# A change to a kernel

A Trainium2 kernel in raw Bass. Each change is traced through the code before it is run; then its result is given, and at the end why.

## The inputs

From the reference program:

~~~python
kernel_name = 'mk_adaln_d2_jaxref_r8_5ba522'
~~~

The reference program's inputs, by name, type and shape:

~~~text
L0_attn_x: float32 [2, 1024, 128]
L0_attn_w_qkv: float32 [384, 128]
L0_attn_b_qkv: float32 [384]
L0_attn_w_lepe: float32 [128, 1, 3]
L0_attn_b_lepe: float32 [128]
L0_ffn_wqkv: float32 [2, 128, 1536]
L0_ffn_q_scale: float32 [2, 64]
L0_ffn_k_scale: float32 [2, 64]
L0_ffn_wo: float32 [2, 512, 128]
L0_ffn_ln_g: float32 [2, 128]
L0_ffn_ln_b: float32 [2, 128]
L0_ffn_w1: float32 [2, 128, 682]
L0_ffn_b1: float32 [2, 682]
L0_ffn_w2: float32 [2, 341, 128]
L0_ffn_b2: float32 [2, 128]
L0_c: float32 [2, 128]
L0_wmod: float32 [128, 768]
L1_attn_Wq: float32 [128, 128]
L1_attn_bq: float32 [128]
L1_attn_Wk: float32 [128, 128]
L1_attn_bk: float32 [128]
L1_attn_Wv: float32 [128, 128]
L1_attn_bv: float32 [128]
L1_attn_gamma: float32 [128]
L1_attn_beta: float32 [128]
L1_ffn_Wg: float32 [4, 128, 4]
L1_ffn_bg: float32 [4, 4]
L1_ffn_W1: float32 [4, 128, 512]
L1_ffn_b1: float32 [4, 512]
L1_ffn_W2: float32 [4, 512, 128]
L1_ffn_b2: float32 [4, 128]
L1_c: float32 [2, 128]
L1_wmod: float32 [128, 768]
~~~

## The kernel

This version passes the check below. Parts that the changes do not touch are left out, as marked.

~~~python
from contextlib import ExitStack, contextmanager
import numpy as np
import concourse.bass as bass
import concourse.mybir as mybir
F32 = mybir.dt.float32
BF16 = mybir.dt.bfloat16
F32R = mybir.dt.float32r
ALU = mybir.AluOpType
ACT = mybir.ActivationFunctionType
AX = mybir.AxisListType
P = 128
BATCH, SEQ, DIM = 2, 1024, 128
TOK = BATCH * SEQ
CHUNK = 512
CHUNKS = TOK // CHUNK
TILES = TOK // P
SEQ_TILES = SEQ // P
EPS = 1e-5
HEADS, HEAD_DIM = 16, 8
GROUP = 4
GROUPS = HEADS // GROUP
# ... lines 22 to 26 left out
RING = 3
DEPTH, W_HEADS, W_DIM, WINDOW, HID = 2, 8, 64, 64, 341
# ... lines 29 to 32 left out
MASKED = -1e37
# ... lines 34 to 44 left out
def shape_constants():
# ... lines 46 to 48 left out
    c["ones_mean"] = np.full((P, P), 1.0 / P, f)
# ... lines 50 to 60 left out
    half = np.arange(0, HEAD_DIM, 2, dtype=f)
    div = np.exp(half * f(-np.log(10000.0) / HEAD_DIM)).astype(f)
# ... lines 63 to 67 left out
    half = np.arange(0, W_DIM, 2, dtype=f)
    inv = (f(1.0) / f(10000.0) ** (half / f(W_DIM))).astype(f)
    t = np.arange(SEQ, dtype=f)
    freqs = t[:, None] * inv[None, :]
    base = ((half + f(0.4 * W_DIM)) / f(1.4 * W_DIM)).astype(f)
    power = (t - SEQ // 2) / f(WINDOW // 2)
    scale = (base[None, :] ** power[:, None]).astype(f)
# ... lines 75 to 78 left out
    c["xpos"] = np.stack([(cos * scale).T[i], (sin * scale).T[i] * sign,
                          (cos / scale).T[i], (sin / scale).T[i] * sign], 1).astype(f)
    q, j = np.arange(P)[:, None], np.arange(KEYS)[None, :]
    band = np.where((j >= q) & (j <= q + WINDOW), 0.0, MASKED).astype(f)
    first = np.where(j < WINDOW, f(MASKED), band).astype(f)
    c["band"] = np.stack([band, first], 1)
# ... lines 85 to 91 left out
def scope(nc):
    before = nc.snapshot_sems()
    yield
    nc.clear_and_free_semaphores(nc.allocated_since(before))
# ... lines 96 to 100 left out
def prologue(nc, k, A):
# ... lines 102 to 106 left out
    with ctx:
        w = ctx.enter_context(nc.sbuf_tensor("wmod", [P, 2, PARTS * DIM], F32))
        e = ctx.enter_context(nc.sbuf_tensor("silu_tmp", [P, 4], F32))
        s = ctx.enter_context(nc.sbuf_tensor("silu_c", [P, 4], F32))
        t = ctx.enter_context(nc.sbuf_tensor("gate_tmp", [P, 2, 2, BATCH], F32))
        ones = ctx.enter_context(nc.sbuf_tensor("pad_ones", [P, SEQ], F32))
        ps = k.psum[:, 0, 0:2 * PARTS * BATCH].rearrange("p (l m b) -> p l m b", l=2, b=BATCH)
        block = ctx.enter_context(nc.Block())
        @block.sync
        def _(sp):
            sp.dma_start(k.c[:, :], A["c"]).then_inc(c_in, 16)
            for l in range(2):
                sp.dma_start(w[:, l, :], A[f"wmod{l}"]).then_inc(w_in, 16)
            sp.dma_start(k.ident[:, :], A["identity"]).then_inc(ident_in, 16)
            sp.dma_start(k.ones_mean[:, :], A["ones_mean"]).then_inc(loaded, 16)
            sp.wait_ge(ones_made, 1)
            for which in range(2):
                for b in range(BATCH):
                    sp.dma_start(k.parts[which, b, :, SPLIT_ROWS:HEAD_ROWS, :], ones[:, :]).then_inc(pads_stored, 16)
            sp.wait_ge(loaded, 32)
            sp.wait_ge(pads_stored, 16 * 2 * BATCH)
        @block.gpsimd
        def _(pool):
            pool.memset(ones[:, :], 1.0).then_inc(ones_made, 1)
        @block.scalar
        def _(act):
            act.dma_start(k.x[:, :], A["x"]).then_inc(loaded, 16)
            act.wait_ge(c_in, 16)
            act.activation(e[:, :], k.c[:, :], ACT.Exp, scale=-1.0).then_inc(exps, 1)
        @block.tensor
        def _(pe):
            pe.wait_ge(w_in, 32)
            pe.wait_ge(silu, 1)
            for l in range(2):
                for m in range(PARTS):
                    last = pe.matmul(ps[:, l, m, :], w[:, l, m * DIM:(m + 1) * DIM],
                                     s[:, l * BATCH:(l + 1) * BATCH], start=True, stop=True)
            last.then_inc(mods, 1)
        @block.vector
        def _(dve):
            n = [0]
            def link(ins):
                n[0] += 1
# ... lines 150 to 155 stand in the diff
            dve.tensor_tensor(s[:, :], k.c[:, :], e[:, :], ALU.mult).then_inc(silu, 1)
            dve.wait_ge(mods, 1)
            link(dve.tensor_copy(k.mod[:, :, :, :], ps))
            link(dve.tensor_scalar(k.mod[:, :, 1::3, :], k.mod[:, :, 1::3, :], 1.0, None, ALU.add))
            link(dve.tensor_scalar(t[:, :, :, :], k.mod[:, :, 2::3, :], 0.0, 2.0, ALU.is_ge, ALU.mult))
            link(dve.tensor_scalar(t[:, :, :, :], t[:, :, :, :], -1.0, None, ALU.add))
            link(dve.tensor_tensor(k.mod[:, :, 2::3, :], k.mod[:, :, 2::3, :], t[:, :, :, :], ALU.mult))
            link(dve.tensor_scalar(k.mod[:, :, 2::3, :], k.mod[:, :, 2::3, :], 0.25, None, ALU.max))
            link(dve.tensor_tensor(k.mod[:, :, 2::3, :], k.mod[:, :, 2::3, :], t[:, :, :, :], ALU.mult))
            dve.wait_ge(ident_in, 16)
            dve.tensor_copy(k.ident_bf[:, :], k.ident[:, :])
LN_SEMS = ("mean", "centred", "squared", "var", "rooted", "inverse", "spread", "scaled", "shifted")
def layer_norm(nc, k, tag, src, dst, scale, shift, residual=None, names=sems):
    mean, centred, squared, var, rooted, inverse, spread, scaled, shifted = names(nc, *(f"{tag}_{n}" for n in LN_SEMS))
    ctx = ExitStack()
    with ctx:
        d = ctx.enter_context(nc.sbuf_tensor(f"{tag}_centred_x", [P, TOK], F32))
        sq = ctx.enter_context(nc.sbuf_tensor(f"{tag}_square", [P, TOK], F32))
        dev = ctx.enter_context(nc.sbuf_tensor(f"{tag}_deviation", [P, TILES], F32))
        inv = ctx.enter_context(nc.sbuf_tensor(f"{tag}_inverse", [P, TILES], F32))
        at = [slice(c * CHUNK, (c + 1) * CHUNK) for c in range(CHUNKS)]
        tiles = [slice(4 * c, 4 * c + 4) for c in range(CHUNKS)]
        var_bank = [k.psum[:, 4 + c % 2, 4 * c:4 * c + 4] for c in range(CHUNKS)]
        spread_bank = [k.psum[:, i, :] for i in (6, 7, 0, 1)]
        block = ctx.enter_context(nc.Block())
        @block.tensor
        def _(pe):
            for c in range(CHUNKS):
                pe.matmul(k.psum[:, c, :], k.ones_mean[:, :], src[:, at[c]], start=True, stop=True).then_inc(mean, 1)
            def variance(c):
                pe.wait_ge(squared, c + 1)
                if c >= 2:
                    pe.wait_ge(rooted, c - 1)
                for t in range(4):
                    i = 4 * c + t
                    last = pe.matmul(var_bank[c][:, t:t + 1], sq[:, i * P:(i + 1) * P], k.ones_mean[:, 0:1],
                                     start=True, stop=True)
                last.then_inc(var, 1)
            def spread_inverse(c):
                pe.wait_ge(inverse, c + 1)
                for t in range(4):
                    i = 4 * c + t
                    last = pe.matmul(spread_bank[c][:, t * P:(t + 1) * P], inv[:, i:i + 1].broadcast_to([P, P]),
# ... lines 199 to 226 left out
        def _(dve):
# ... lines 228 to 233 left out
            def rescale(c):
                dve.wait_ge(spread, c + 1)
                dve.scalar_tensor_tensor(d[:, at[c]], d[:, at[c]], scale(c * CHUNK // SEQ), spread_bank[c],
# ... lines 237 to 253 left out
class OperandRing:
    def __init__(self, nc, k, tag, ctx):
        def tiles(name):
            return [ctx.enter_context(nc.sbuf_tensor(f"{tag}_{name}{r}", [P, SEQ], F32R)) for r in range(RING)]
        self.parts = k.parts
        self.q, self.k = tiles("q_op"), tiles("k_op")
        self.loaded = sems(nc, *(f"{tag}_operands_loaded{r}" for r in range(RING)))
    def load(self, sp, unit):
        r, heads = unit % RING, slice(unit % GROUPS * GROUP, (unit % GROUPS + 1) * GROUP)
# ... lines 263 to 265 left out
def project_heads(nc, k, tag, h, A, rotary, operands):
# ... lines 267 to 273 left out
    with ctx:
        def sb(name, shape, dt=F32):
            return ctx.enter_context(nc.sbuf_tensor(f"{tag}_{name}", shape, dt))
# ... lines 277 to 279 left out
        part = [sb(n, [P, 2, TOK], F32R) for n in ("hi", "lo")]
# ... lines 281 to 356 left out
        def _(act):
# ... lines 358 to 360 left out
            def exp_low(s):
                act.wait_ge(floored, s + 1)
                act.activation(tmp[:, s, :], tmp[:, s, :], ACT.Exp).then_inc(exped, 1)
# ... lines 364 to 367 left out
            def hi(s):
# ... lines 369 to 380 left out
            for s in range(NU + 3):
# ... lines 382 to 385 left out
                if s >= 3:
                    hi(s - 3)
# ... lines 388 to 390 left out
        def _(dve):
# ... lines 392 to 406 left out
            def lo(s):
                dve.wait_ge(hi_done, s + 1)
                low_part(dve, of(part[1], s), val[:, s, :], of(part[0], s)).then_inc(lo_done, 1)
            for s in range(NU + 4):
                if rotary and s < NU:
                    ramps(s)
                if rotary and 1 <= s < NU + 1:
                    times_cos(s - 1)
                if rotary and 2 <= s < NU + 2:
                    times_sin(s - 2)
                if s >= 4:
                    lo(s - 4)
                if not rotary and s % 2 == 1 and s < NU:
                    c = s // 2
                    dve.wait_ge(v_done, c + 1)
                    dve.tensor_tensor(same[:, cols[c]], vraw[:, cols[c]], vraw[:, cols[c]], ALU.is_equal)\
                       .then_inc(sined, 1)
                    dve.memset(k.v_ch[:, cols[c]], 0.0).then_inc(sined, 1)
                    dve.wait_ge(sined, 2 * c + 2)
                    dve.copy_predicated(k.v_ch[:, cols[c]], same[:, cols[c]].bitcast(mybir.dt.uint32),
                                        vraw[:, cols[c]]).then_inc(v_clean, 1)
        @block.gpsimd
        def _(pool):
            def feature_sum(s):
                pool.wait_ge(exped, s + 1)
                pool.wait_ge(drained, s + 1)
                pool.tensor_tensor(val[:, s, :], val[:, s, :], tmp[:, s, :], ALU.add).then_inc(feature, 1)
            def rotary_sum(s):
                pool.wait_ge(swap_drained, s + 1)
                pool.tensor_tensor(val[:, s, :], val[:, s, :], tmp[:, s, :], ALU.add).then_inc(operand, 1)
            if rotary:
                for s in range(NU + 2):
                    if s < NU:
                        feature_sum(s)
                    if s >= 2:
                        rotary_sum(s - 2)
def attention(nc, k, tag, scale, causal, operands, pool_aside=None):
    (hm_ready, ring_ready, ring_free, st_ready, exp_done, pv_done,
     v_staged, v_ready0, masked, evacuated, hi_done, rec_done, tri_loaded) = sems(
        nc, *(f"{tag}_{n}" for n in (
            "max_parts_ready", "ring_filled",
            "ring_drained", "scores_ready", "exp_done", "values_added", "v_staged", "v_cleared",
            "diagonal_masked", "sums_evacuated", "max_hi_done", "reciprocal_ready",
            "triangle_loaded")))
    (z_stored,) = sems(nc, f"{tag}_z_stored")
    m_rows = sems(nc, *(f"{tag}_max_rows_loaded{half}" for half in range(2)))
    STEPS = 2 * SEQ_TILES
    MAXES = GROUP * SEQ_TILES
# ... lines 455 to 461 stand in the diff
            return ctx.enter_context(nc.sbuf_tensor(f"{tag}_{name}", shape, dt))
        q_op, k_op, loaded = operands.q, operands.k, operands.loaded
        probs = sb("probs", [P, PB, GROUP, CHUNK])
        stage_v = [sb(f"v1_{r}", [P, SEQ_TILES, GROUP, 32]) for r in range(RING)]
        neg = sb("neg_max", [P, SEQ_TILES, GROUP])
        neg_parts = sb("neg_parts", [P, SEQ_TILES, GROUP, 2], BF16)
        neg_rows = sb("neg_rows", [2 * GROUP, SEQ], F32R)
        sums = sb("sums", [P, 2, CHUNK])
        rec = sb("rec", [P, 4, GROUP])
        if causal:
            stage_vo = [sb(f"v0_{r}", [P, SEQ_TILES, GROUP, 32]) for r in range(RING)]
            only_ones = sb("only_ones", [P, 32])
            diag = sb("diag", [P, 2, GROUP, P])
            triangle = sb("triangle", [P, P])
        st_bank = [k.psum[:, i, :] for i in range(3)]
        ring = [k.psum[:, 3 + 2 * i:5 + 2 * i, :].rearrange("p a n -> p (a n)") for i in range(2)]
        out_bank = k.psum[:, 7, :]
        def loop(engine, body):
            for it in range(UNITS):
                body(it, it - 1 if it else None, it // RING, it % RING)
        def is_last(it):
            return isinstance(it, int) and it == UNITS - 1
        def entries(it):
            first, last = isinstance(it, int) and it == 0, is_last(it)
            out = []
            for s in range(STEPS):
                for arg in (2 * s + AHEAD, 2 * s + 1 + AHEAD):
                    if arg < MAXES:
                        out.append((s, "max", arg, 0))
                    elif not last:
                        out.append((s, "max", arg - MAXES, 1))
                if s == 1 and not first:
                    out.append((s, "turn", 1, -1))
                if s == 5:
                    out.append((s, "rows", 1, 0))
                if s == SEQ_TILES + 1:
                    out.append((s, "turn", 0, 0))
                if s == SEQ_TILES + 5 and not last:
                    out.append((s, "rows", 0, 1))
            return out
        def base_of(it):
            return FIRST if isinstance(it, int) and it == 0 else it * ENTRIES + (FIRST - 1)
        def parity(it):
            return FIRST % 2 if isinstance(it, int) and it == 0 else (FIRST + ENTRIES - 1) % 2
        def max_at(arg):
            half, rest = arg // (MAXES // 2), arg % (MAXES // 2)
            return (2, 0, 3, 1)[rest % 4], 4 * half + rest // 4
        def done(it, kind, arg):
            return base_of(it) + [e[1:3] for e in entries(it)].index((kind, arg)) + 1
        block = ctx.enter_context(nc.Block())
        @block.sync
        def _(sp):
            def rows(it, half):
                sp.wait_ge(ring_free, FIRST if it + half == 0 else done(it, "rows", 1) if half else done(it - 1, "rows", 0))
                for j in range(GROUP):
                    sp.dma_start(q_op[it % RING][HEAD_ROWS * j + SPLIT_ROWS:HEAD_ROWS * j + ROWS,
                                                 half * CHUNK:(half + 1) * CHUNK].bitcast(F32),
                                 neg_rows[2 * j:2 * j + 2, half * CHUNK:(half + 1) * CHUNK].bitcast(F32)).then_inc(m_rows[half], 16)
            def store_z(it):
                b, g = it // GROUPS, it % GROUPS
                sp.wait_ge(ring_free, done(it, "turn", 0) + 1 if is_last(it) else done(it + 1, "turn", 1))
                for j in range(GROUP):
                    sp.dma_start(k.z[b, g * GROUP + j].rearrange("(t p) d -> p t d", p=P),
                                 k.att[:, :, it, j * HEAD_DIM:(j + 1) * HEAD_DIM]).then_inc(z_stored, 16)
            for unit in range(1, RING):
                operands.load(sp, unit)
            rows(0, 0)
            for it in range(UNITS):
                rows(it, 1)
                if it + 1 < UNITS:
                    rows(it + 1, 0)
                if it + RING < UNITS:
                    sp.wait_ge(exp_done, GROUP * STEPS * (it + 1))
                    operands.load(sp, it + RING)
                if causal:
                    store_z(it)
            if causal:
                sp.wait_ge(z_stored, 16 * GROUP * UNITS)
        @block.tensor
        def _(pe):
            def claim(n, base, odd):
                if not (isinstance(base, int) and base + n < 2):
                    pe.wait_ge(ring_free, base + n - 1)
                return ring[(n + odd) % 2]
            def max_half(buf, arg, r, half):
                j, t = max_at(arg)
                rows = slice(HEAD_ROWS * j, HEAD_ROWS * j + SPLIT_ROWS)
                return pe.matmul(buf[:, half * CHUNK:(half + 1) * CHUNK], q_op[r][rows, t * P:(t + 1) * P],
                                 k_op[r][rows, half * CHUNK:(half + 1) * CHUNK], start=True, stop=True)
            def entry(n, base, odd, kind, arg, it):
                buf = claim(n, base, odd)
                if kind == "rows":
                    pe.wait_ge(hm_ready, 2 * it + arg + 1)
                    for t in range(4):
                        last = pe.matmul(buf[0:2 * GROUP, t * P:(t + 1) * P],
                                         neg_parts[:, arg * 4 + t, :, :].rearrange("p h c -> p (h c)"),
                                         k.ident_bf[:, :], start=True, stop=True)
                else:
                    pe.wait_ge(evacuated, 2 * it + arg + 1)
                    for t in range(4):
                        last = pe.transpose(buf[:, t * P:(t + 1) * P], sums[:, arg, t * P:(t + 1) * P], k.ident[:, :])
                last.then_inc(ring_ready, 1)
            def score(it, r, s, j):
                half, t = s // SEQ_TILES, s % SEQ_TILES
                e = GROUP * s + j
                if not (isinstance(it, int) and GROUP * STEPS * it + e < 3):
                    pe.wait_ge(exp_done, it * (GROUP * STEPS) + e - 2)
                rows = slice(HEAD_ROWS * j, HEAD_ROWS * j + ROWS)
# ... lines 570 to 600 stand in the diff
                for s in range(STEPS):
                    if s % SEQ_TILES == 0:
                        pe.wait_ge(m_rows[s // SEQ_TILES], 16 * GROUP * (it + 1))
                    for j in range(0, GROUP, 2):
                        n, (at, kind, arg, later) = todo[0] if todo else (0, (s + 1, "", 0, 0))
                        paired = at == s and kind == "max"
                        score(it, r, s, j)
                        if paired:
                            todo.pop(0)
                            if later and arg == 0:
                                pe.wait_ge(loaded[(r + 1) % RING], 32 * (uses + (r + 1) // RING + 1))
                            buf = claim(n, base, odd)
                            max_half(buf, arg, (r + later) % RING, 0)
# ... lines 614 to 634 stand in the diff
                    n += 1
                    if arg == MAXES // 2 + 1:
                        entry(n, 0, 0, "rows", 0, 0)
                        n += 1
            first()
            loop(pe, body)
        @block.scalar
        def _(act):
            def take_sums(it, half):
                act.wait_ge(pv_done, it * STEPS + (half + 1) * SEQ_TILES)
                act.activation(sums[:, half, :], out_bank, ACT.Copy).then_inc(evacuated, 1)
            def body(it, before, uses, r):
                for s in range(STEPS):
                    for j in range(GROUP):
                        e = GROUP * s + j
                        act.wait_ge(st_ready, it * (GROUP * STEPS) + e + 1)
                        if j == 0 and not (isinstance(it, int) and it * STEPS + s < PB):
# ... lines 652 to 660 stand in the diff
            loop(act, body)
        @block.vector
        def _(dve):
            def entry(n, base, odd, kind, arg, it):
                buf = ring[(n + odd) % 2]
                dve.wait_ge(ring_ready, base + n + 1)
                if kind == "max":
                    j, t = max_at(arg)
                    ins = dve.tensor_reduce(neg[:, t, j:j + 1], buf, AX.X, ALU.max, negate=True)
                    ins.then_inc(ring_free, 1)
                    if (arg + 1) % (MAXES // 2) == 0:
                        half = arg // (MAXES // 2)
                        at = slice(4 * half, 4 * half + 4)
                        dve.wait_ge(ring_free, base + n + 1)
                        dve.tensor_copy(neg_parts[:, at, :, 0], neg[:, at, :]).then_inc(hi_done, 1)
                        dve.wait_ge(hi_done, 2 * it + half + 1)
                        dve.tensor_tensor(neg_parts[:, at, :, 1], neg[:, at, :], neg_parts[:, at, :, 0], ALU.subtract)\
                           .then_inc(hm_ready, 1)
                elif kind == "rows":
                    if not (isinstance(it, int) and it == 0):
                        dve.wait_ge(m_rows[arg], 16 * GROUP * it)
                    dve.wait_ge(hm_ready, 2 * it + arg + 1)
                    dve.tensor_copy(neg_rows[:, arg * CHUNK:(arg + 1) * CHUNK], buf[0:2 * GROUP, 0:CHUNK])\
                       .then_inc(ring_free, 1)
                else:
                    tile = buf[:, 0:CHUNK].rearrange("p (t h c) -> p t h c", t=4, c=32)
                    if is_last(it):
                        dve.wait_ge(ring_free, base + n)
                    dve.reciprocal(rec[:, :, :], tile[:, :, :, HEAD_DIM]).then_inc(rec_done, 1)
                    dve.wait_ge(rec_done, 2 * it + arg + 1)
                    out = k.att[:, 4 * arg:4 * arg + 4, it, :].rearrange("p t (h c) -> p t h c", c=HEAD_DIM)
                    num = tile[:, :, :, 0:HEAD_DIM]
                    by = rec[:, :, :].unsqueeze(3).broadcast_to([P, 4, GROUP, HEAD_DIM])
                    dve.tensor_tensor(out, num, by, ALU.mult).then_inc(ring_free, 1)
            def body(it, before, uses, r):
                odd = parity(it)
                for n, (s, kind, arg, later) in enumerate(entries(it)):
                    entry(n, base_of(it), odd, kind, arg, before if later < 0 else it + later)
                if is_last(it):
                    entry(len(entries(it)), base_of(it), odd, "turn", 1, it)
            def first():
                n = 0
                for arg in range(AHEAD):
                    entry(n, 0, 0, "max", arg, 0)
                    n += 1
                    if arg == MAXES // 2 + 1:
                        entry(n, 0, 0, "rows", 0, 0)
                        n += 1
            first()
            loop(dve, body)
        @block.gpsimd
        def _(pool):
            if causal:
                pool.dma_start(triangle[:, :], k.A["triangle"]).then_inc(tri_loaded, 16)
                pool.wait_ge(tri_loaded, 16)
            stages = stage_v + (stage_vo if causal else [])
            for t in stages:
                pool.memset(t[:, :, :, :], 0.0).then_inc(v_ready0, 1)
            n = len(stages)
            if causal:
                pool.memset(only_ones[:, :], 0.0).then_inc(v_ready0, 1)
                n += 1
            pool.wait_ge(v_ready0, n)
            for t in stage_v:
                pool.memset(t[:, :, :, HEAD_DIM:HEAD_DIM + 1], 1.0).then_inc(v_ready0, 1)
            n += RING
            if causal:
                pool.memset(only_ones[:, HEAD_DIM:HEAD_DIM + 1], 1.0).then_inc(v_ready0, 1)
                n += 1
            pool.wait_ge(v_ready0, n)
            def stage(it, r):
                src = k.v_tok[:, :, it, :].rearrange("p t (h c) -> p t h c", c=HEAD_DIM)
                if causal:
                    pool.tensor_copy(stage_vo[r][:, :, :, 0:HEAD_DIM], src)
                pool.tensor_copy(stage_v[r][:, :, :, 0:HEAD_DIM], src).then_inc(v_staged, 1)
            def body(it, before, uses, r):
                if not is_last(it):
                    if not (isinstance(it, int) and it == 0):
                        pool.wait_ge(pv_done, it * STEPS)
                    stage(it + 1, (r + 1) % RING)
                if causal:
                    for t in range(SEQ_TILES):
                        s = t if t < 4 else SEQ_TILES + t
                        pool.wait_ge(exp_done, it * (GROUP * STEPS) + GROUP * (s + 1))
                        if not (isinstance(it, int) and it * SEQ_TILES + t < 2):
                            back = t - 2 if t >= 2 else t + 6
                            sb_ = back if back < 4 else SEQ_TILES + back
                            pool.wait_ge(pv_done, (it if t >= 2 else it - 1) * STEPS + sb_ + 1)
                        at = (t % 4) * P
                        pool.tensor_tensor(diag[:, t % 2, :, :], probs[:, s % PB, :, at:at + P],
                                           triangle[:, :].unsqueeze(1).broadcast_to([P, GROUP, P]), ALU.mult)\
                            .then_inc(masked, 1)
            stage(0, 0)
            if pool_aside is not None:
                pool_aside(pool)
            loop(pool, body)
class Lepe:
    def __init__(self, nc, k, A, ctx):
        self.loaded, self.taps_done = sems(nc, "taps_loaded", "taps_done")
        self.tap = ctx.enter_context(nc.sbuf_tensor("lepe_taps", [P, 4], F32))
        self.acc = ctx.enter_context(nc.sbuf_tensor("lepe", [P, BATCH, SEQ], F32))
        self.term = ctx.enter_context(nc.sbuf_tensor("lepe_term", [P, BATCH, SEQ], F32))
        self.v = k.v_ch[:, :].rearrange("p (b n) -> p b n", b=BATCH)
        self.source = A["lepe"]
    def convolve(self, pool):
        tap, acc, term, v = self.tap, self.acc, self.term, self.v
        pool.dma_start(tap[:, :], self.source).then_inc(self.loaded, 16)
        pool.wait_ge(self.loaded, 16)
        pool.tensor_scalar(acc[:, :, :], v, tap[:, 1:2], tap[:, 3:4], ALU.mult, ALU.add).then_inc(self.taps_done, 1)
        n = 1
        for weight, dst, src in ((0, slice(1, SEQ), slice(0, SEQ - 1)), (2, slice(0, SEQ - 1), slice(1, SEQ))):
            pool.wait_ge(self.taps_done, n)
            pool.tensor_scalar(term[:, :, dst], v[:, :, src], tap[:, weight:weight + 1], None, ALU.mult)\
                .then_inc(self.taps_done, 1)
            pool.wait_ge(self.taps_done, n + 1)
            pool.tensor_tensor(acc[:, :, dst], acc[:, :, dst], term[:, :, dst], ALU.add).then_inc(self.taps_done, 1)
            n += 2
def residual_attention(nc, k, tag, lepe):
    turned, drained = sems(nc, f"{tag}_att_turned", f"{tag}_turned_drained")
    gate = lambda b: k.mod[:, 0, 2, b:b + 1]
    acc, x = lepe.acc, k.x[:, :].rearrange("p (b n) -> p b n", b=BATCH)
    with nc.Block() as block:
        @block.tensor
        def _(pe):
            for c in range(CHUNKS):
                b, t0 = c // 2, c % 2 * 4
                for t in range(4):
                    last = pe.transpose(k.psum[:, c, t * P:(t + 1) * P],
                                        k.att[:, t0 + t, b * GROUPS:(b + 1) * GROUPS, :].rearrange("p g c -> p (g c)"),
                                        k.ident[:, :])
                last.then_inc(turned, 1)
        @block.vector
        def _(dve):
            def add_gated(c):
                b, at = c // 2, slice(c % 2 * CHUNK, (c % 2 + 1) * CHUNK)
                dve.wait_ge(drained, c + 1)
# ... lines 797 to 806 left out
        def sb(name, shape, dt=F32):
            return ctx.enter_context(nc.sbuf_tensor(f"win_{name}", shape, dt))
# ... lines 809 to 863 left out
def shift_tokens(dve, s, done=None):
    half = DIM // 2
    y = s.y[:, :].rearrange("p (b n) -> p b n", b=BATCH)
    h = s.h[:, :].rearrange("p (b n) -> p b n", b=BATCH)
    dve.tensor_copy(h[0:half], y[0:half])
    dve.tensor_copy(h[half:P, :, 1:SEQ], y[half:P, :, 0:SEQ - 1])
    last = dve.memset(h[half:P, :, 0:1], 0.0)
    if done is not None:
        last.then_inc(done, 1)
def split_pair_weights(dve, s, high_done, before):
    high_part(dve, s.wj_high[:, :, :], s.wj[:, 0:4, :]).then_inc(high_done, 1)
    dve.wait_ge(high_done, before + 1)
# ... lines 876 to 897 left out
def head_pair(nc, k, s, A, l, j):
    NB = 4
    NS = 3
    TURN, VALUES = 3, 5
    with (rearmed(nc, "pair_projected", "pair_squared", "pair_sums", "pair_rooted", "pair_floored", "pair_inverse",
# ... lines 903 to 909 left out
          nc.sbuf_tensor("pair_sq", [P, 2, 2, CHUNK], F32) as sq,
          nc.sbuf_tensor("pair_tmp", [P, 2, 4, CHUNK], F32) as tmp,
          nc.sbuf_tensor("pair_first_root", [P, 1], F32) as first_root,
          nc.sbuf_tensor("win_sm", [P, NB, 2, KEYS], F32) as sm,
          nc.sbuf_tensor("win_p", [P, NB, 2, 2 * P], F32) as pr,
          nc.sbuf_tensor("win_pt", [P, NB, 2, 2, P], F32) as pt,
          nc.sbuf_tensor("win_max", [P, TILES, 2], F32) as mx,
          nc.sbuf_tensor("win_nb", [P, TILES, 2], F32) as nb,
          nc.sbuf_tensor("win_rs", [P, TILES, 2], F32) as rs,
          nc.sbuf_tensor("win_ri", [P, TILES, 2], F32) as ri,
# ... lines 920 to 931 left out
        def near(i):
            return (1,) if i % SEQ_TILES == 0 else (0, 1)
# ... lines 934 to 939 left out
        def _(pe):
# ... lines 941 to 992 left out
            def turn(i):
# ... lines 994 to 996 left out
                for e in range(2):
                    for a in near(i):
                        last = pe.transpose(t_bank(i)[:, e, a, :], pr[:, i % NB, e, a * P:(a + 1) * P], k_ident)
                last.then_inc(turned, 1)
            def values(i):
                pe.wait_ge(copied, i + 1)
                if i % 4 == 0 and i >= 8:
                    pe.wait_ge(out_done, i // 4 - 1)
                for e in range(2):
                    for a in near(i):
                        last = pe.matmul(o_bank(i)[e * W_DIM:(e + 1) * W_DIM, :],
                                         s.v[:, i - 1 + a, e * W_DIM:(e + 1) * W_DIM], pt[:, i % NB, e, a, :],
                                         start=a == near(i)[0], stop=a == 1)
                last.then_inc(values_done, 1)
# ... lines 1011 to 1013 left out
            for i in range(TILES + VALUES):
# ... lines 1015 to 1023 left out
                if i >= VALUES:
                    values(i - VALUES)
        @block.scalar
        def _(act):
# ... lines 1028 to 1054 left out
            for i in range(TILES + TURN):
                if i < TILES:
# ... lines 1057 to 1061 left out
                    for e in range(2):
                        act.activation(pr[:, i % NB, e, WINDOW:2 * P], sm[:, i % NB, e, :], ACT.Exp,
                                       bias=nb[:, i, e:e + 1], scale=s.q_scale[:, 0, i, e:e + 1],
# ... lines 1065 to 1068 left out
        def _(dve):
# ... lines 1070 to 1109 left out
            def mask(i):
# ... lines 1111 to 1113 left out
                for e in range(2):
                    dve.tensor_tensor_reduce(sm[:, i % NB, e, :], s_bank(i)[:, e, :],
                                             s.band[:, int(i % SEQ_TILES == 0), :], 1.0, MASKED * 10,
# ... lines 1117 to 1136 left out
        def _(pool):
# ... lines 1138 to 1144 left out
            pool.memset(pr[:, :, :, 0:WINDOW], 0.0).then_inc(cleared, 1)
            for i in range(TILES):
# ... lines 1147 to 1149 left out
                pool.tensor_tensor(pr[:, i % NB, :, WINDOW:2 * P], pr[:, i % NB, :, WINDOW:2 * P],
# ... lines 1151 to 1173 left out
def geglu(nc, k, s):
    NT = len(HID_TILES)
    with (rearmed(nc, "ffn_h_high", "ffn_h_split", "ffn_a", "ffn_g", "ffn_gelu", "ffn_gated", "ffn_out", "ffn_added") as
          (high, split, a_ready, g_ready, gelu_done, gated, out_ready, added),
          nc.sbuf_tensor("ffn_gelu_x", [P, 2, NT, CHUNK], F32) as gelu,
          nc.sbuf_tensor("ffn_hidden", [P, 2, NT, CHUNK], F32) as hid,
          nc.Block() as block):
        @block.tensor
        def _(pe):
            def up_product(c, i, m, first):
                w, at = slice(first + i * P, first + i * P + m), slice(c * CHUNK, (c + 1) * CHUNK)
                return matmul_split(pe, k.psum[0:m, i if first == 0 else 3 + i, :], s.w1_high[:, w], s.w1_low[:, w],
# ... lines 1186 to 1244 left out
def add_heads(nc, k, tag, h, once):
# ... lines 1246 to 1248 left out
    with (nc.sbuf_tensor(f"{tag}_z_raw", [P, TILES, DIM], F32) as raw,
          nc.sbuf_tensor(f"{tag}_z_same", [P, TILES, DIM], F32) as same,
          nc.sbuf_tensor(f"{tag}_z_tok", [P, TILES, DIM], F32) as z, nc.Block() as block):
# ... lines 1252 to 1283 left out
def causal_block(nc, k, A, part):
    with ExitStack() as a:
        k.v_ch = a.enter_context(nc.sbuf_tensor("v_ch1", [P, TOK], F32))
        k.v_tok = a.enter_context(nc.sbuf_tensor("v_tok1", [P, SEQ_TILES, UNITS, 32], F32))
        k.att = a.enter_context(nc.sbuf_tensor("att1", [P, SEQ_TILES, UNITS, 32], F32))
# ... lines 1289 to 1297 left out
def experts(nc, k, A, part):
    with ExitStack() as ctx:
        def sb(name, shape, dt=F32):
            return ctx.enter_context(nc.sbuf_tensor(f"moe_{name}", shape, dt))
# ... lines 1302 to 1369 left out
        with (nc.Fori(0, ROUNDS) as r,
# ... lines 1371 to 1378 left out
            def _(pe):
# ... lines 1380 to 1400 left out
                def turn_weights(c):
# ... lines 1402 to 1404 left out
                    for t in range(4):
                        last = pe.matmul(k.psum[0:W_ROWS, 6, t * P:(t + 1) * P],
                                         w_parts[:, 4 * c + t, :, :].rearrange("p a e -> p (a e)"),
                                         k.ident_bf[:, :], start=True, stop=True)
# ... lines 1409 to 1436 left out
            def _(act):
# ... lines 1438 to 1447 left out
                for n in range(NSTEP):
# ... lines 1449 to 1456 left out
                    if n == 0:
                        act.wait_ge(shifted, 1)
                        act.activation(ex[:, :, :], ex[:, :, :], ACT.Exp).then_inc(exped, 1)
# ... lines 1460 to 1485 left out
            def _(dve):
                n = [0]
                def link(ins):
                    n[0] += 1
                    ins.then_inc(chain, 1)
# ... lines 1491 to 1519 left out
                    link(dve.tensor_tensor(rank[:, :, 0:m], rank[:, :, 0:m], wins[:, :, 0:m], ALU.subtract))
                link(dve.tensor_scalar(rank[:, :, :], rank[:, :, :], 2.0, None, ALU.is_lt))
                dve.wait_ge(exped, 1)
                link(dve.tensor_tensor(ex[:, :, :], ex[:, :, :], rank[:, :, :], ALU.mult))
                link(dve.tensor_reduce(total[:, :], ex[:, :, :], AX.X, ALU.add))
                link(dve.reciprocal(total[:, :], total[:, :]))
                link(dve.tensor_tensor(weight[:, :, :], ex[:, :, :], wide(total[:, :].unsqueeze(2)), ALU.mult))
                for a in range(W_PARTS):
                    dve.tensor_copy(w_parts[:, :, a, :], weight[:, :, :]).then_inc(parts, 1)
                    if a + 1 < W_PARTS:
                        dve.wait_ge(parts, a + 1)
                        link(dve.tensor_tensor(weight[:, :, :], weight[:, :, :], w_parts[:, :, a, :], ALU.subtract))
                def weigh(i):
                    dve.wait_ge(down_done, i + 1)
                    dve.wait_ge(copied, i + 1)
                    if i >= 2:
                        dve.wait_ge(added, i - 1)
                    dve.scalar_tensor_tensor(term[:, i % 2, :], k.psum[:, 4 + i % 2, :],
                                             b2[:, i % EXPERTS:i % EXPERTS + 1], spread_w[:, i % 2, :],
                                             ALU.add, ALU.mult).then_inc(weighted, 1)
                def split_cur(c):
                    dve.wait_ge(added, EXPERTS * (c + 1))
                    high_part(dve, cur_high[:, cols[c]], cur[:, cols[c]]).then_inc(cur_high_done, 1)
                    dve.wait_ge(cur_high_done, c + 1)
                    low_part(dve, cur_low[:, cols[c]], cur[:, cols[c]], cur_high[:, cols[c]]).then_inc(cur_split, 1)
                for i in range(NSTEP):
                    if i + 1 < NSTEP:
                        split_hidden(i + 1)
                    weigh(i)
                    if i % EXPERTS == 2 and i > EXPERTS:
                        split_cur(i // EXPERTS - 1)
                split_cur(CHUNKS - 1)
        with nc.Block() as block:
            @block.vector
            def _(dve):
                for c in range(CHUNKS):
                    dve.scalar_tensor_tensor(k.x[:, cols[c]], cur[:, cols[c]], part(1, 5)(c * CHUNK // SEQ),
                                             k.x[:, cols[c]], ALU.mult, ALU.add)
def build(nc, A, out, stages="ABCD"):
    k = Core()
    k.A = A
    with ExitStack() as ctx:
        def sb(name, shape, dt=F32):
            return ctx.enter_context(nc.sbuf_tensor(name, shape, dt))
# ... lines 1564 to 1569 stand in the diff
        k.mod = sb("mod", [P, 2, 6, BATCH])
        k.psum = ctx.enter_context(nc.psum_tensor("psum", [P, 8, 512], F32))
        k.parts = nc.dram_tensor("qk_parts", (2, BATCH, HEADS, HEAD_ROWS, SEQ), F32).ap()
        k.z = nc.dram_tensor("z_heads", (BATCH, HEADS, SEQ, HEAD_DIM), F32).ap()
        prologue(nc, k, A)
        m = k.mod
        def part(l, i):
            return lambda b: m[:, l, i, b:b + 1]
        if "A" in stages:
            with scope(nc), ExitStack() as a:
                k.v_ch = a.enter_context(nc.sbuf_tensor("v_ch0", [P, TOK], F32))
                k.v_tok = a.enter_context(nc.sbuf_tensor("v_tok0", [P, SEQ_TILES, UNITS, 32], F32))
                k.att = a.enter_context(nc.sbuf_tensor("att0", [P, SEQ_TILES, UNITS, 32], F32))
                lepe = Lepe(nc, k, A, a)
                with ExitStack() as ring:
                    operands = OperandRing(nc, k, "att0", ring)
                    with nc.sbuf_tensor("h0", [P, TOK], F32) as h:
                        layer_norm(nc, k, "ln0", k.x, h, part(0, 1), part(0, 0))
                        project_heads(nc, k, "rot", h, A, True, operands)
                    attention(nc, k, "att0", 1.0 / float(np.sqrt(HEAD_DIM)), False, operands, lepe.convolve)
                residual_attention(nc, k, "res0", lepe)
        if "B" in stages:
            with scope(nc):
                windowed_layers(nc, k, A, part)
        if "C" in stages:
            with scope(nc):
                causal_block(nc, k, A, part)
        if "D" in stages:
            with scope(nc):
                experts(nc, k, A, part)
        (stored,) = sems(nc, "x_stored")
        with nc.Block() as block:
            @block.sync
            def _(sp):
                sp.dma_start(out, k.x[:, :]).then_inc(stored, 16)
                sp.wait_ge(stored, 16)
def lay_out(inputs):
    i = {n: np.asarray(a) for n, a in inputs.items()}
    f = np.ascontiguousarray
    A = dict(shape_constants())
    A["x"] = f(i["L0_attn_x"].reshape(TOK, DIM).T)
    A["c"] = f(np.concatenate([i["L0_c"], i["L1_c"]]).T)
    A["wmod0"], A["wmod1"] = i["L0_wmod"], i["L1_wmod"]
# ... lines 1613 to 1655 left out
~~~

## The check

Each version is built for the chip and then run in the instruction-level simulator with its race detector on. The run must end, and the outputs must be finite and agree with the reference within bounds. A version can fail by a data race, a semaphore race, a deadlock, NaN or inf, wrong values, a read of memory that it has not written, or a refusal by the build. The simulator fills memory that was never written with NaN and refuses most reads of bytes that still belong to an earlier tile.

## Change 1, to the kernel above

~~~diff
--- before.py
+++ after.py
@@ -150,6 +150,8 @@
                 ins.then_inc(chain, 1)
                 dve.wait_ge(chain, n[0])
             dve.memset(k.eps[:, :], EPS)
+            dve.memset(k.busy_bf[:, :], 0.375)
+            dve.memset(k.zero_bf[:, :], 0.0)
             dve.wait_ge(exps, 1)
             link(dve.tensor_scalar(e[:, :], e[:, :], 1.0, None, ALU.add))
             link(dve.reciprocal(e[:, :], e[:, :]))
@@ -455,7 +457,7 @@
     ENTRIES = MAXES + 2 + 2
     AHEAD = 22
     FIRST = AHEAD + 1
-    PB = 4
+    PB = 6
     ctx = ExitStack()
     with ctx:
         def sb(name, shape, dt=F32):
@@ -570,31 +572,40 @@
                 mm = pe.matmul(st_bank[(r + e) % 3], k_op[r][rows, t * P:(t + 1) * P],
                                q_op[r][rows, half * CHUNK:(half + 1) * CHUNK], start=True, stop=True)
                 mm.then_inc(st_ready, 1)
-            def values(it, r, s):
+            def stir():
+                for j in range(GROUP):
+                    pe.matmul(out_bank[32 * j:32 * j + 32, :], k.zero_bf[:, :], k.busy_bf[:, :],
+                              start=False, stop=False, skip_group_check=True)
+            def values(it, r, s, side):
                 half, t = s // SEQ_TILES, s % SEQ_TILES
+                lo, hi = side * CHUNK // 2, (side + 1) * CHUNK // 2
                 pe.wait_ge(exp_done, it * (GROUP * STEPS) + GROUP * (s + 1))
-                if s == 0:
+                if s == 0 and side == 0:
                     pe.wait_ge(v_staged, it + 1)
-                if t == 0 and not (isinstance(it, int) and 2 * it + half == 0):
+                if t == 0 and side == 0 and it + half > 0:
                     pe.wait_ge(evacuated, 2 * it + half)
                 first, final = t == 0, t == SEQ_TILES - 1
-                full = CHUNK if not causal else min(max(t - 4 * half, 0) * P, CHUNK)
+                cut = hi if not causal else min(max((t - 4 * half) * P, lo), hi)
+                at = (t - 4 * half) * P
+                on_diagonal = causal and lo <= at < hi
                 for j in range(GROUP):
                     out = out_bank[32 * j:32 * j + 32, :]
                     pr = probs[:, s % PB, j, :]
-                    if full:
-                        last = pe.matmul(out[:, 0:full], stage_v[r][:, t, j, :], pr[:, 0:full],
-                                         start=first, stop=final and full == CHUNK, skip_group_check=causal)
-                    if full < CHUNK:
-                        last = pe.matmul(out[:, full:CHUNK], only_ones[:, :], pr[:, full:CHUNK],
-                                         start=first, stop=final, skip_group_check=causal)
-                if causal and 0 <= t - 4 * half < 4:
+                    if cut > lo:
+                        last = pe.matmul(out[:, lo:cut], stage_v[r][:, t, j, :], pr[:, lo:cut],
+                                         start=first, stop=final, skip_group_check=True)
+                    if cut < hi:
+                        last = pe.matmul(out[:, cut:hi], only_ones[:, :], pr[:, cut:hi],
+                                         start=first, stop=final, skip_group_check=True)
+                if on_diagonal:
                     pe.wait_ge(masked, it * SEQ_TILES + t + 1)
-                    at = (t - 4 * half) * P
                     for j in range(GROUP):
                         last = pe.matmul(out_bank[32 * j:32 * j + 32, at:at + P], stage_vo[r][:, t, j, :],
                                          diag[:, t % 2, j, :], start=False, stop=final, skip_group_check=True)
-                last.then_inc(pv_done, 1)
+                if side == 1:
+                    last.then_inc(pv_done, 1)
+                else:
+                    stir()
             def body(it, before, uses, r):
                 base, odd = base_of(it), parity(it)
                 todo = list(enumerate(entries(it)))
@@ -614,21 +625,27 @@
                         score(it, r, s, j + 1)
                         if paired:
                             max_half(buf, arg, (r + later) % RING, 1).then_inc(ring_ready, 1)
-                    if s >= 1:
-                        values(it, r, s - 1)
-                    elif before is not None:
-                        values(before, (r - 1) % RING, STEPS - 1)
+                        back, side = (s - 2, 1) if j == 0 else (s - 1, 0)
+                        if back >= 0:
+                            values(it, r, back, side)
+                        elif before is not None:
+                            values(before, (r - 1) % RING, STEPS + back, side)
                     while todo and todo[0][1][0] == s:
                         n, (_, kind, arg, later) = todo.pop(0)
                         entry(n, base, odd, kind, arg, before if later < 0 else it + later)
                 if is_last(it):
-                    values(it, r, STEPS - 1)
+                    values(it, r, STEPS - 2, 1)
+                    for side in range(2):
+                        values(it, r, STEPS - 1, side)
                     entry(len(entries(it)), base, odd, "turn", 1, it)
             def first():
                 pe.wait_ge(loaded[0], 32)
                 n = 0
                 for arg in range(AHEAD):
                     buf = claim(n, 0, 0)
+                    if arg >= AHEAD // 2:
+                        for _ in range(3):
+                            pe.matmul(buf[:, 0:CHUNK], k.ident_bf[:, :], k.busy_bf[:, :], start=True, stop=True)
                     for half in range(2):
                         last = max_half(buf, arg, 0, half)
                     last.then_inc(ring_ready, 1)
@@ -652,9 +669,9 @@
                             act.wait_ge(pv_done, it * STEPS + s - PB + 1)
                         ins = act.activation(probs[:, s % PB, j, :], st_bank[(r + e) % 3], ACT.Exp, scale=scale)
                         ins.then_inc(exp_done, 1)
-                        if j == 0 and s == 1 and before is not None:
+                        if j == 1 and s == 1 and before is not None:
                             take_sums(before, 1)
-                        if j == 0 and s == SEQ_TILES + 1:
+                        if j == 1 and s == SEQ_TILES + 1:
                             take_sums(it, 0)
                 if is_last(it):
                     take_sums(it, 1)
@@ -1564,6 +1581,8 @@
         k.x = sb("x_ch", [P, TOK])
         k.ident = sb("ident", [P, P])
         k.ident_bf = sb("ident_bf", [P, P], BF16)
+        k.busy_bf = sb("busy_bf", [P, CHUNK], BF16)
+        k.zero_bf = sb("zero_bf", [P, 32], BF16)
         k.ones_mean = sb("ones_mean_sb", [P, P])
         k.c = sb("c_cols", [P, 2 * BATCH])
         k.eps = sb("eps", [P, 1])
~~~

### Trace

1. The hunks in order:
 - Prologue DVE: two memsets, `k.busy_bf` = 0.375 and `k.zero_bf` = 0.0, no increment attached.
 - `PB` 4 to 6: `probs` becomes [P, 6, 4, 512] fp32, and the slot index `s % PB` and the ACT wait on `pv_done` change.
 - PE: new `stir()`, four bf16 matmuls over all 512 columns of `out_bank` (bank 7), `start=False`.
 - PE: `values` gains `side`: columns 0:256 or 256:512 of bank 7, `start=first` on each, `pv_done` only on side 1, `stir()` after side 0.
 - PE body: side 1 of step s-2 after scores j=0,1; side 0 of step s-1 after scores j=2,3. The tail for the last unit follows suit.
 - `first()`: three filler matmuls into `buf[:, 0:CHUNK]` for arg >= 11.
 - ACT: `take_sums` moves from j == 0 to j == 1.
 - `build`: `busy_bf` [P,512] bf16 and `zero_bf` [P,32] bf16.

2. New constants. Who writes `busy_bf` and `zero_bf` before PE reads them? `dve.memset(k.busy_bf[:, :], 0.375)` and the zero memset are in the prologue's DVE program. The reads are in `attention`, a later block, after `layer_norm` and `project_heads`. DVE's queue is strict FIFO, and before PE reads anything in attention it has consumed many DVE results. Operand forms: bf16 stationary [128,32], bf16 moving [128,512], fp32 PSUM output at partition 32j; 512 fp32 is one bank. Legal.

3. Space. `probs` grows by 2*4*512*4 = 16 KiB per partition, to 48 KiB. For block A the large printed tensors are: probs 48, operands 6*4 = 24, stage_v 12, v_ch/v_tok/att 24, lepe 16, neg_rows and sums 8, x 8. That is 140 KiB, with small ones beside it, against about 208. The causal block drops lepe and adds stage_vo 12 and diag 4. Not near the limit.

4. Ring of 6 over 16 steps. Is slot reuse across units ordered, since 16 is no multiple of 6? ACT at it=1, s=0 writes slot 0, last read by step 12 of unit 0, but waits only for `pv_done` >= 16 + 0 - 6 + 1 = 11. That wait alone is too weak: step 12 needs 13. The other wait is `act.wait_ge(st_ready, ...)` for score (1, 0, 0). PE issues that score after step 15's body, which held values(13, side 1) and values(14, side 0), so both sides of 12 precede it. The Trainium skill, on the TensorE page, states that MATMULs start and complete in program order, so the score's increment covers those reads. s=1, slot 1, last step 13: same cover. s=2, slot 2, last step 14: values(14,1) is at step 0 of unit 1, before score s=2. s=3, slot 3, last step 15: values(15,1) is at step 1, before score s=3. s=4 and 5 reuse slots of steps 10 and 11. The pool's reads of `probs` for `diag` are covered by PE's `masked` wait inside values. Closed by `st_ready`.

5. Deadlock around the sums. Unit it, half 0: values(7,1) comes at s=9 after scores e=36,37 and raises `pv_done` to 16*it+8. ACT finishes exp 37, then `take_sums(it, 0)` waits for 16*it+8, already issued by PE. PE goes on to scores 38 and 39; the latter needs `exp_done` 37, which exp 36 gives. Then values(8,0) waits for `exp_done` 36 and `evacuated` 2*it+1, which ACT supplies. At s=1, values(15,1) of the previous unit is after scores 4,5; ACT takes sums after exp 5, and values(0,0) waits `evacuated` 2*it. No cycle. For the last unit, values(14,1), (15,0), (15,1) reach 16*UNITS before the last `take_sums`. Closed.

6. Causal diagonal. Unit 0, t=0: side 0, `cut` = 0, the ones matmul on 0:256, then diag at 0:128. t=2: side 0 `cut` = 256, side 1 `cut` = max(256,256) = 256, and diag at 256. Each t in the four diagonal steps meets exactly one side. Reuse of `diag[t%2]` waits for `pv_done` of t-2, raised by side 1 after either side's diag matmul. Closed.

7. Does `stir` collide with ACT's read of bank 7? It follows side 0 only. At t=0 side 0 has waited on `evacuated`, and after t=7 side 1 nothing touches bank 7 until that wait. No overlap. Its product is 0 * 0.375 = 0: where the bit is set it adds zero, where clear it writes zero and sets the bit.

8. Fillers in `first()`: `claim(n, 0, 0)` runs before them, they write the bank of `buf` that `max_half(..., 0)` then overwrites with `start=True`, and `ring_ready` comes after. Inputs `ident_bf` and `busy_bf` are finite. Closed.

9. Two starts in one bank. What does the second `start=first` do at t=0? Unit 0, half 0, quadrant j:
 - s=1, values(0, side 0): `out[:, 0:256]`, `start=True`. Bits of the bank in quadrant j are cleared, columns 0:256 written, their bits set.
 - `stir`: columns 0:256 get +0; columns 256:512 have clear bits, become 0, and their bits are set.
 - s=2, j=0, values(0, side 1): `out[:, 256:512]`, `start=True` because `first = t == 0` ignores `side`.
 The Trainium skill's PSUM page says a first matmul clears the bits over the whole 2 KiB bank in each quadrant it writes, whichever bytes it writes, leaving data. So bits of 0:256 are now clear while the t=0 sum sits there.
 - s=2, j=2, values(1, side 0): `start=False` on 0:256. Clear bits mean overwrite, so the t=0 sum is lost. In the causal case both pieces, 0:128 and 128:256, are likewise overwritten.

10. Is something placed to save it? The only PE work between values(0,1) and values(1,0) is scores j=2,3 in banks 0 to 2 and max halves in banks 3 to 6. A stir there would itself have overwritten. Did the old code also open two groups? At t=0 non-causal `full` was 512, one matmul; causal `full` was 0, one matmul over 0:512. One start per quadrant, so the fault is new. `skip_group_check=True`, now unconditional, asks that these groups not be checked, so a refusal over them is not expected.

11. Size. Side 1 (256:512) is intact. For side 0, key tile 0 drops from numerator and denominator column `HEAD_DIM`, in both halves of every unit. Non-causal: queries average over 7 of 8 key tiles. Causal half 0: query tile 0 loses its own diagonal term, its first key tile's numerator. The denominator still holds seven tiles of positive exps, so the reciprocal stays finite. The middle unit (it=4, s=2) and the last repeat this.

12. Weighing. Ring reuse, sums handshake, stir and fillers close. The lost key tile 0 contribution in columns 0:256 is certain on every schedule, since one in-order PE queue produces it, and the simulator follows the written-bits. No race or NaN comes with it. The forecast is finite but wrong values; the remaining doubt is how widely the simulator's start clears bits and how wide the bounds are.

Verdict before the run: it gives wrong values (chance of passing: 10 in 100).

### Result

The version produced NaN or inf.

~~~text
NonfiniteError: att1_rec has 264 nonfinite elements, 1.611328125%
~~~

## Trying a fix

Step 9 finds it: side 1's second `start` makes key tile 0 vanish from columns 0:256. `att1_rec` inverts that denominator; where the surviving exps all underflow, it is zero, likely giving the 264 nonfinite elements. One start per quadrant, on side 0, must remain.

~~~diff
--- before.py
+++ after.py
@@ -585,5 +585,5 @@
                 if t == 0 and side == 0 and it + half > 0:
                     pe.wait_ge(evacuated, 2 * it + half)
-                first, final = t == 0, t == SEQ_TILES - 1
+                first, final = t == 0 and side == 0, t == SEQ_TILES - 1
                 cut = hi if not causal else min(max((t - 4 * half) * P, lo), hi)
                 at = (t - 4 * half) * P
~~~

Side 0 at t=0 issues one starting matmul per quadrant, causal or not, and clears the whole bank's bits. `stir` then writes zeros to 256:512 and sets their bits, so side 1 adds onto zero while 0:256 keeps its sum. No wait, count or space changes. The remaining risk is a fault hidden behind the nonfinite value, in the ring of six or the sums handshake, and both retrace as ordered. Chance of passing: 90 in 100.

The patched version passed the check.

The run confirms that one start per quadrant clears the failure and that no further fault shows under this check; the patched version was not run on a chip. The patch cures the fault and gives up no overlap, buffer or filler of the change. The flag could equally stand in the two `start=` arguments of `values`. The run does not prove the ring of six, the `stir()` calls or the later `take_sums` singly, and no denominator was printed, so the underflow stays likely.

## Why change 1 failed

By the Trainium skill's PSUM page, a `first_mm` matmul clears the written-bits of its whole 2 KiB bank in each quadrant it writes, and leaves the data in the columns it does not write; the next matmul without it onto those columns overwrites. Before the change, t = 0 issued one starting matmul per quadrant over all 512 columns. This was measured on trn2, so a chip would lose the same sums.

The trace in hindsight. Steps 9 and 10 reached the cause. Step 11 went wrong: "The denominator still holds seven tiles of positive exps, so the reciprocal stays finite", and step 12 carried it on as "No race or NaN comes with it". Positive in real arithmetic was taken for nonzero in fp32, without any bound on the scores.

The printed code shows the risk. The maximum comes from `dve.tensor_reduce(neg[:, t, j:j + 1], buf, AX.X, ALU.max, negate=True)` over both halves of the keys. Only a tile that holds it is sure to supply an exponential near 1, so dropping that tile can remove the floor under the sum. No clamp stands before `dve.reciprocal`. The printed code sets no spread of scores, so inf could be seen as a real possibility but not as a certainty. The run stopped at `att1_rec`, before any comparison of outputs, so NaN or inf should have ranked beside or above wrong values.

Step 4's recount of slots holds: steps 12 to 15 occupy slots 0 to 3, and the PE order covers them. The patched version keeps that indexing and passed.

To carry over. When one PSUM bank's accumulation is split by columns and the parts interleave, let only the first matmul issued in each quadrant of the bank carry the start. A later start in that bank and quadrant loses no sum only if no other columns there still have an addition to come. If a softmax denominator can lose the tile that holds its row maximum, test whether the rest can underflow to zero before forecasting finite output.
